# A change to a kernel

A Trainium2 kernel in raw Bass. Each change is traced through the code before it is run; then its result is given, and at the end why.

## The inputs

The reference program's inputs, by name, type and shape:

~~~text
L0_attn_x: float32 [8, 256, 256]
L0_attn_qkv_w: float32 [768, 256]
L0_attn_qkv_norm_w: float32 [256]
L0_attn_proj_w: float32 [256, 256]
L0_attn_proj_norm_w: float32 [256]
L0_attn_norm_w: float32 [256]
L0_attn_s: float32 [16]
L0_ffn_gate_w: float32 [256, 64]
L0_ffn_bias: float32 [64]
L0_ffn_w_gate: float32 [64, 256, 96]
L0_ffn_w_up: float32 [64, 256, 96]
L0_ffn_w_down: float32 [64, 96, 256]
L0_ffn_ws_gate: float32 [256, 96]
L0_ffn_ws_up: float32 [256, 96]
L0_ffn_ws_down: float32 [96, 256]
L0_c: float32 [8, 256]
L0_wmod: float32 [256, 1536]
~~~

## The kernel

This version passes the check below. Parts that the changes do not touch are left out, as marked.

~~~python
from contextlib import ExitStack
import concourse.bass as bass
from concourse import mybir
ALU = mybir.AluOpType
ACT = mybir.ActivationFunctionType
F32 = mybir.dt.float32
BF16 = mybir.dt.bfloat16
U32 = mybir.dt.uint32
AX_X = mybir.AxisListType.X
RADD = bass.bass_isa.ReduceOp.add
P = 128
B, N, C = 8, 256, 256
HEADS, HD = 16, 16
T = 128
NT = N // T
KC = C // P
HPJ = HEADS // KC
E, TOPK, F = 64, 6, 96
G, KG = 8, 4
EG = E // G
CAP = 2 * (256 * TOPK // E)
# ... lines 22 to 33 stand in the diff
QUADS = RING // 2
NBUF = 2
EPS_F = 1.1920928955078125e-07
EPS_LN = 1e-5
EPS_O = 1e-6
ROUTE_SCALE = 2.5
MAGIC = 12582912.0
ROUTE_STEPS = 17
OUT = -1.0e30
PICK = -2.0e30
def spread(ap, at, n):
    dims = [list(d) for d in ap.ap]
    dims.insert(at, [0, n])
    return bass.AP(ap.tensor, ap.offset, dims)
def seen(eng, sem, count):
    if isinstance(count, int) and count <= 0:
        return
    eng.wait_ge(sem, count)
def adaln_attention_moe(nc, x, qkv_w, qkv_norm_w, proj_w, proj_norm_w, norm_w, s, gate_w, bias,
                        w_gate, w_up, w_down, ws_gate, ws_up, ws_down, c, wmod, out):
    with ExitStack() as ctx:
        def sb(name, shape, dt=F32):
            return ctx.enter_context(nc.sbuf_tensor(name, shape, dt))
# ... lines 57 to 63 stand in the diff
        ones_bf = sb("ones_bf", [P, P], BF16)
        half_exp = sb("half_exp", [P, 2, 2])
        diff = sb("diff", [P, T])
        t_left = sb("t_left", [P, 1])
# ... lines 68 to 74 stand in the diff
        s_row = sb("s_row", [P, HEADS])
        s_part = sb("s_part", [P, KC])
        neg_s = sb("neg_s", [P, HEADS])
        neg_s_part = sb("neg_s_part", [P, KC])
        lam_q = sb("lam_q", [P, KC, T])
        lam_rev = sb("lam_rev", [P, HEADS])
        even_odd = sb("even_odd", [P, 2])
        head_block = sb("head_block", [P, P])
        w_qkv = sb("w_qkv", [P, KC, 3 * C])
        w_proj = sb("w_proj", [P, KC, C])
# ... lines 85 to 104 left out
        gb_all = sb("gb_all", [P, B, C])
# ... lines 106 to 110 left out
        z1 = sb("z1", [P, NT, C])
        hT = sb("hT", [P, KC, N])
        hsq = sb("hsq", [P, KC, N])
# ... lines 114 to 116 left out
        qT = sb("qT", [P, KC, N])
        k_eo = [sb(f"k_eo{i}", [P, KC, N]) for i in range(2)]
# ... lines 119 to 134 left out
        z2 = sb("z2", [P, NT, C])
        h2s = sb("h2s", [P, NT, C])
        h2row = [sb(f"h2row{i}", [P, NT, ROWW]) for i in range(2)]
        h2T = sb("h2T", [P, KC, N])
        pre = sb("pre", [P, B * NT, C])
# ... lines 140 to 148 left out
        g_pen = sb("g_pen", [P, NT, G])
        e_val = sb("e_val", [P, NT, E])
        e_best = sb("e_best", [P, NT, 8])
        e_rep = sb("e_rep", [P, NT, E])
        sel = sb("sel", [P, NT, E])
        sel_bf = sb("sel_bf", [P, NT, E], BF16)
        carry = sb("carry", [P, NT, E], BF16)
        w_raw = sb("w_raw", [P, NT, E])
        w_sum = sb("w_sum", [P, NT])
        w_rec = sb("w_rec", [P, NT])
# ... lines 159 to 164 stand in the diff
        s_h = sb("s_h", [F, N])
        sh_g = sb("sh_g", [P, NT, C])
        egu = sb("egu", [P, QUADS, 2, 4, KC, F])
        ed = sb("ed", [F, QUADS, 4, C])
# ... lines 169 to 176 stand in the diff
                            for i in range(XBUF // 2 - 2)]
        xr = [row_bufs[i // 2][:, i % 2] for i in range(XBUF)]
        xt = [attn[:, i].rearrange("p (k r) -> p k r", k=KC) for i in range(NBUF)]
        e_exp = [z1[:, i, 0:F] for i in range(NBUF)]
        e_gu = [z2[:, i, 0:F] for i in range(NBUF)]
        e_h = [h2s[:, i, 0:F] for i in range(NBUF)]
        e_ht = [s_h[:, 0:P], s_h[:, P:N]]
        e_out = ([oT[:, i].rearrange("p j t -> p (j t)") for i in range(NT)]
                 + [osq[:, i].rearrange("p j t -> p (j t)") for i in range(OBUF - NT)])
        flat = egu[:].rearrange("p a g e k f -> p (a g e k f)")
        qkv_raw = flat[:, 0:6 * C].rearrange("p (a c) -> p a c", a=6)
        proj_raw = flat[:, 6 * C:8 * C].rearrange("p (a c) -> p a c", a=2)
# ... lines 189 to 198 stand in the diff
        ps_b = ctx.enter_context(nc.psum_tensor("ps_b", [P, 512], F32))
        ps_c = ctx.enter_context(nc.psum_tensor("ps_c", [P, 512], F32))
        e_xt = [ps_a[:, 0:C], ps_b[:, 0:C]]
        e_gups = [ps_s[:, i, 0:2 * F] for i in range(NBUF)]
        e_hts = [ps_s[0:F, NBUF + i, 0:P] for i in range(NBUF)]
# ... lines 204 to 212 stand in the diff
        mk0 mk1 pv0 pv1 o_taken os_done f1 f5 f_ready proj_done attn_ready x2_ready ln2_ve ln2_rstd
# ... lines 214 to 231 stand in the diff
            with eng.Fori(0, (B - 4) // 2) as i:
                step(2 * i + 3, 1, i + 1, i + 1)
                step(2 * i + 4, 0, i + 2, i + 1)
            step(B - 1, 1, (B - 1) // 2, (B - 2) // 2)
            step(B, 0, B // 2, (B - 1) // 2)
            step(B + 1, 1, (B + 1) // 2, B // 2)
        def pair_steps(eng, step):
            for q in range(-1, 2):
                step(q, 0, q)
            turns = (PAIRS - 3) // RING
            with eng.Fori(0, turns) as i:
                for m in range(2, 2 + RING):
                    step(RING * i + m, i, m)
            for q in range(RING * turns + 2, PAIRS + 2):
# ... lines 246 to 253 left out
        def _(sp):
            sp.dma_start(c_sb[:], c).then_inc(S["ld_c"], 16)
            sp.dma_start(s_row[:], spread(s, 0, P)).then_inc(S["ld_small"], 16)
            for j in range(KC):
                for a in range(HPJ):
                    sp.dma_start(s_part[HD * a:HD * a + HD, j:j + 1], spread(s[HPJ * j + a:HPJ * j + a + 1], 0, HD)
                                 ).then_inc(S["ld_small"], 16)
            sp.dma_start(xa[:], x_t[0]).then_inc(S["ld_xa"], 16)
            sp.dma_start(gate_sb[:], gate_w.rearrange("(k p) e -> p k e", p=P)).then_inc(S["ld_gate"], 16)
            sp.dma_start(ws_gu[:, :, 0], ws_gate.rearrange("(k p) f -> p k f", p=P)).then_inc(S["ld_shared"], 16)
            sp.dma_start(ws_gu[:, :, 1], ws_up.rearrange("(k p) f -> p k f", p=P)).then_inc(S["ld_shared"], 16)
            sp.dma_start(ws_d[:], ws_down).then_inc(S["ld_shared"], 16)
            sp.wait_ge(S["c_zero"], 1)
            sp.dma_start(rows_dram.rearrange("(p r) c -> p (r c)", p=P).rearrange("p (a n) -> p a n", n=4 * ROWW),
                         spread(zeros, 1, ROWS // P // 4)).then_inc(S["st_zero"], 16)
            sp.wait_ge(S["m_rows"], 1)
            sp.dma_start(mod_dram, mod_rows[:]).then_inc(S["st_mod"], 16)
            sp.wait_ge(S["st_mod"], 16)
            sp.dma_start(gb_all[:], spread(mod_dram[:, 3 * C:4 * C], 0, P)).then_inc(S["ld_gb"], 16)
            sp.wait_ge(S["q_tp"], 1)
            sp.wait_ge(S["m_mm"], 1)
            def load_quad(r, slot):
                sp.dma_start(egu[:, slot, 0], wg_v[r]).then_inc(S[f"ld_quad{slot}"], 16)
                sp.dma_start(egu[:, slot, 1], wu_v[r]).then_inc(S[f"ld_quad{slot}"], 16)
                sp.dma_start(ed[:, slot], wd_v[r]).then_inc(S[f"ld_quad{slot}"], 16)
            def step(s, par, h, hp):
                if at_end(s, B):
                    return
                if not at_end(s, B - 1):
                    sp.wait_ge(S["z1_ready"], s + 1)
                    sp.dma_start(xa[:], x_t[s + 1]).then_inc(S["ld_xa"], 16)
                seen(sp, S["h2_ready"], s - 1)
                sp.dma_start(mod_b[par][:].rearrange("p a c -> p (a c)"),
                             spread(mod_dram[s, 0:3 * C], 0, P)).then_inc(S[f"ld_modb{par}"], 16)
                if before(s, 3):
                    for r in range(QUADS * s // 3, QUADS * (s + 1) // 3):
                        load_quad(r, r)
                seen(sp, S["x2_ready"], s)
                sp.dma_start(xres[:], x_t[s]).then_inc(S["ld_xres"], 16)
            token_steps(sp, step)
            for par in range(2):
                sp.wait_ge(S[f"st_rows{par}"], 16 * B // 2 * NT * TOPK)
            def load_rows(d, buf):
                sp.dma_start(row_bufs[buf], rows_v[d]).then_inc(S[f"ld_xr{buf}"], 16)
            for d in range(XBUF // 2):
                load_rows(d, d)
            for d in range(XBUF // 2, PAIRS // 2):
                first = 2 * d - XBUF
                sp.wait_ge(S["xtp"], first + 2)
                sp.wait_ge(S["put_row"], first + 2)
                load_rows(d, d % (XBUF // 2))
                if first // 2 + QUADS < PAIRS // 2:
                    sp.wait_ge(S["dnp"], first + 2)
# ... lines 307 to 328 stand in the diff
            last_row = g.to_reg(ROWS - 1)
            g.memset(zeros, 0.0).then_inc(S["c_zero"], 1)
            g.memset(ident[:], 0.0)
            g.memset(upper[:], 1.0)
            g.memset(head_block[:], 1.0)
            g.memset(half_exp[:, 0], -0.5)
            g.memset(half_exp[:, 1], 0.5)
            g.memset(y_zeros[:], 0.0)
            for i in range(2):
                g.memset(v_eo[i][:], 0.0)
            g.memset(carry[:], 0.0)
            g.memset(stat_w[:], 1.0)
# ... lines 341 to 352 stand in the diff
                   allow_small_or_imprecise_dtypes=True).then_inc(S["c_fill"], 1)
            pool.wait_ge(S["c_fill"], 1)
            g.affine_select(out=ident[:], in_=ident[:], pattern=[[-1, P]], compare_op=ALU.not_equal, fill=1.0,
                            base=0, channel_multiplier=1)
            g.affine_select(out=upper[:], in_=upper[:], pattern=[[1, P]], compare_op=ALU.is_ge, fill=0.0,
                            base=-1, channel_multiplier=-1)
            hb = head_block[:].rearrange("p (g e) -> p g e", e=HD)
            g.affine_select(out=hb, in_=hb, pattern=[[-HD, HPJ], [0, HD]], compare_op=ALU.is_ge, fill=0.0,
                            base=0, channel_multiplier=1).then_inc(S["c_shape"], 1)
            pool.wait_ge(S["c_shape"], 1)
            g.affine_select(out=hb, in_=hb, pattern=[[HD, HPJ], [0, HD]], compare_op=ALU.is_ge, fill=0.0,
                            base=HD - 1, channel_multiplier=-1).then_inc(S["c_shape"], 1)
            pool.wait_ge(S["q_abs"], 1)
            g.partition_all_reduce(abs_all[:], abs_sum[:], P, RADD).then_inc(S["q_all"], 1)
            pool.wait_ge(S["c_decay0"], 1)
            dv = decay[:].rearrange("p r j q t -> p (r j q) t")
            g.affine_select(out=dv, in_=dv, pattern=[[0, HEADS], [1, T]], compare_op=ALU.is_ge, fill=0.0,
                            base=0, channel_multiplier=-1).then_inc(S["c_decay"], 1)
# ... lines 371 to 373 left out
            def settle(at):
                return g.tensor_tensor(pool_pad[:, at:at + 1], half_exp[:, 0, 0:1], half_exp[:, 0, 0:1], ALU.add)
            def dispatch(b, par, tile):
                if tile == 0:
# ... lines 378 to 380 left out
                    settle(par)
                for j in range(TOPK):
                    g.indirect_dma_start(
                        out=rows_dram, out_offset=bass.IndirectOffsetOnAxis(ap=slot_ix[par][:, tile, j:j + 1], axis=0),
                        in_=h2row[par][:, tile, :], in_offset=None, bounds_check=last_row,
                        oob_is_err=False).then_inc(S[f"st_rows{par}"], 16)
            def step(s, par, h, hp):
# ... lines 388 to 395 left out
                if not before(s, 1) and not at_end(s, B + 1):
# ... lines 397 to 399 left out
                    g.tensor_tensor(h2s[:], z2[:], spread(mod_b[1 - par][:, 2], 1, NT), ALU.mult).then_inc(S["h2_mul"], 1)
                    pool.wait_ge(S["h2_mul"], s)
                    seen(pool, S["h2t_done"], s - 2)
                    seen(pool, S[f"st_rows{1 - par}"], 16 * NT * TOPK * hp)
                    g.tensor_tensor(h2row[1 - par][:, :, 0:C], h2s[:], spread(mod_b[1 - par][:, 1], 1, NT),
                                    ALU.add).then_inc(S["h2_ready"], 1)
                if not before(s, 2):
                    for tile in range(NT):
                        dispatch(s - 2, par, tile)
            pool.wait_ge(S["ln1_ve"], 1)
            g.tensor_tensor(rstd1[:], ve1[:], half_exp[:, 0], ALU.pow).then_inc(S["ln1_rstd"], 1)
# ... lines 411 to 454 stand in the diff
            a.dma_start(qkv_raw, qkv_w.rearrange("(a p) c -> p a c", p=P)).then_inc(S["ld_qkvw"], 16)
            a.dma_start(proj_raw, proj_w.rearrange("(a p) c -> p a c", p=P)).then_inc(S["ld_projw"], 16)
            a.dma_start(wmod_sb, wmod.rearrange("(k p) n -> p k n", p=P)).then_inc(S["ld_wmod"], 16)
            for i, w in enumerate((qkv_norm_w, norm_w, proj_norm_w)):
                a.dma_start(norm_cols[:, i], w.rearrange("(k p) -> p k", p=P),
                            allow_slow_non_contiguous=True).then_inc(S["ld_norms"], 16)
            a.dma_start(bias_row[:], spread(bias, 0, P)).then_inc(S["ld_norms"], 16)
            def copy(out_, in_, scale=1.0):
                return a.activation(out_, in_, ACT.Copy, scale=scale)
            act.wait_ge(S["ld_c"], 16)
            a.activation(c_sig[:], c_sb[:], ACT.Exp, scale=-1.0).then_inc(S["m_exp"], 1)
            act.wait_ge(S["c_neg"], 1)
            for h in range(HEADS):
                last = a.activation(decay[:, h % 8 // 2, h // 8, h % 2], diff[:], ACT.Exp, scale=neg_s[:, h:h + 1])
            last.then_inc(S["c_decay0"], 1)
            for j in range(KC):
                a.activation(lam_q[:, j], trow[:], ACT.Exp, scale=neg_s_part[:, j:j + 1])
            a.activation(lam_rev[:], neg_s[:], ACT.Exp, scale=t_left[:, 0:1]).then_inc(S["c_lam"], 1)
            def norm1_out(b, par):
# ... lines 474 to 477 left out
                for j in range(KC):
                    last = a.activation(hT[:, j], ps_a[:, N * j:N * j + N], ACT.Identity,
                                        scale=mod_cur[par][:, 2 + j:3 + j], bias=mod_cur[par][:, j:j + 1])
                last.then_inc(S["hT_ready"], 1)
                for j in range(KC):
                    last = a.activation(hsq[:, j], ps_a[:, N * j:N * j + N], ACT.Square,
                                        scale=mod_cur[par][:, 2 + j:3 + j], bias=mod_cur[par][:, j:j + 1])
                last.then_inc(S["hsq_ready"], 1)
            def step(s, par, h, hp):
# ... lines 487 to 493 stand in the diff
                    copy(qT[:].rearrange("p j t -> p (j t)"), ps_a[:]).then_inc(S["q_taken"], 1)
                    act.wait_ge(S["k_done"], s + 1)
                    for i in range(2):
                        last = copy(k_eo[i][:].rearrange("p j t -> p (j t)"), ps_b[:], even_odd[:, i:i + 1])
                    last.then_inc(S["k_taken"], 1)
                    act.wait_ge(S["v_done"], s + 1)
                    act.wait_ge(S["rr2_ready"], s + 1)
                    copy(v_full[:], ps_c[:, 0:C], rr2[:, 0:1])
                    for tile in range(NT):
# ... lines 503 to 511 left out
                    copy(oT[:].rearrange("p i j t -> p (i j t)"), ps_o[:])
                    a.activation(osq[:].rearrange("p i j t -> p (i j t)"), ps_o[:], ACT.Square).then_inc(S["o_taken"], 1)
                if has_prev:
                    act.wait_ge(S["lg_done"], s)
                    seen(act, S["r1"], s - 1)
                    a.activation(r_exp[:].rearrange("p i e -> p (i e)"), ps_b[:, 0:NT * E], ACT.Exp,
                                 scale=-1.0).then_inc(S["lg_exp"], 1)
                if not at_end(s, B - 1):
                    norm1_out(s + 1, 1 - par)
                if has_prev:
# ... lines 522 to 531 stand in the diff
                    a.activation(e_exp[m % NBUF], e_gups[m % NBUF][:, 0:F], ACT.Tanh,
                                 scale=0.5).then_inc(S["ge_exp"], 1)
                if not before(q, 1) and not at_end(q, PAIRS + 1):
                    act.wait_ge(S["htp"], q)
                    copy(e_ht[(m - 1) % NBUF], e_hts[(m - 1) % NBUF]).then_inc(S["ht_taken"], 1)
                if not before(q, 2):
                    n = m % NBUF
                    act.wait_ge(S["dnp"], q - 1)
                    act.wait_ge(S["wcol_ready"], q - 1)
                    act.wait_ge(S["e_free"], q - 1 + (WBUF - OBUF))
# ... lines 542 to 547 stand in the diff
            def settle():
                v.memset(pad[:], 0.0)
            def norm_stats(b, x_, bn, mv, ve, pre_):
                for i in range(NT):
                    last = v.bn_stats(bn[:, i], x_[:, i])
                last.then_inc(S[pre_ + "_step"], 1)
                dve.wait_ge(S[pre_ + "_step"], 2 * b + 1)
                settle()
                for i in range(NT):
                    last = v.bn_aggr(mv[:, i], bn[:, i])
                last.then_inc(S[pre_ + "_step"], 1)
                dve.wait_ge(S[pre_ + "_step"], 2 * b + 2)
                v.tensor_scalar(ve[:], mv[:, :, 1], EPS_LN, None, ALU.add).then_inc(S[pre_ + "_ve"], 1)
            def norm_apply(b, x_, mv, rstd, z, pre_, z_sem):
                dve.wait_ge(S[pre_ + "_rstd"], b + 1)
                for i in range(NT):
                    last = v.tensor_scalar(z[:, i], x_[:, i], mv[:, i, 0:1], rstd[:, i:i + 1], ALU.subtract, ALU.mult)
                last.then_inc(S[z_sem], 1)
            def norm1_stats(b):
                dve.wait_ge(S["ld_xa"], 16 * (b + 1))
                norm_stats(b, xa, bn1, mv1, ve1, "ln1")
            def norm1_apply(b, par):
                seen(dve, S["xt_done"], b)
                norm_apply(b, xa, mv1, rstd1, z1, "ln1", "z1_ready")
# ... lines 572 to 574 left out
            v.tensor_scalar(c_sig[:], c_sig[:], 1.0, None, ALU.add).then_inc(S["prologue_step"], 1)
# ... lines 576 to 580 left out
            v.tensor_reduce(abs_sum[:, 0:1], qkv_raw, mybir.AxisListType.XY, ALU.add, apply_absolute_value=True)
            dve.wait_ge(S["ld_projw"], 16)
            v.tensor_reduce(abs_sum[:, 1:2], proj_raw, mybir.AxisListType.XY, ALU.add,
                            apply_absolute_value=True).then_inc(S["q_abs"], 1)
            dve.wait_ge(S["m_tp"], 1)
            v.tensor_copy(c_cols[:].rearrange("p k b -> p (k b)"), ps_o[:, 0:KC * B]).then_inc(S["m_ct"], 1)
            dve.wait_ge(S["ld_small"], 16 * (1 + HEADS))
            dve.wait_ge(S["ld_norms"], 16 * 4)
            dve.wait_ge(S["c_fill"], 1)
            v.tensor_scalar(neg_s[:], s_row[:], -1.0, None, ALU.mult)
# ... lines 591 to 596 stand in the diff
            v.tensor_scalar(even_odd[:, 0:1], part_bit[:], -1.0 / HD, 1.0, ALU.mult, ALU.add)
            v.tensor_tensor(q_scale[:, 0], norm_cols[:, 1], norm_cols[:, 1], ALU.mult).then_inc(S["prologue_step"], 1)
            dve.wait_ge(S["prologue_step"], 4)
            v.tensor_scalar(stat_w[:, :, 1], q_scale[:, 0], EPS_F, None, ALU.add)
            v.tensor_tensor(q_scale[:, 1], norm_cols[:, 1], norm_cols[:, 2], ALU.mult).then_inc(S["c_misc"], 1)
            dve.wait_ge(S["q_all"], 1)
            v.tensor_scalar(w_mean[:, 0:1], abs_all[:, 0:1], 1.0 / (3 * C * C), 1e-5, ALU.mult, ALU.max)
            v.tensor_scalar(w_mean[:, 1:2], abs_all[:, 1:2], 1.0 / (C * C), 1e-5, ALU.mult,
                            ALU.max).then_inc(S["prologue_step"], 1)
            dve.wait_ge(S["prologue_step"], 5)
            v.reciprocal(w_inv[:], w_mean[:]).then_inc(S["prologue_step"], 1)
            dve.wait_ge(S["c_misc"], 1)
# ... lines 609 to 611 left out
            v.tensor_scalar(qkv_raw, qkv_raw, w_inv[:, 0:1], MAGIC, ALU.mult, ALU.add)
            v.tensor_scalar(proj_raw, proj_raw, w_inv[:, 1:2], MAGIC, ALU.mult, ALU.add).then_inc(S["prologue_step"], 1)
            dve.wait_ge(S["prologue_step"], 7)
            v.tensor_scalar(qkv_raw, qkv_raw, MAGIC, 1.0, ALU.subtract, ALU.min)
            v.tensor_scalar(proj_raw, proj_raw, MAGIC, 1.0, ALU.subtract, ALU.min).then_inc(S["prologue_step"], 1)
# ... lines 617 to 623 left out
            v.tensor_scalar(mc[:, 2 * B:4 * B], ps_o[:, 64 + 2 * B:64 + 4 * B], 1.0, None, ALU.add).then_inc(S["m_cols"], 1)
# ... lines 625 to 637 left out
            v.tensor_scalar(mod_rows[:, 2 * C:3 * C], mod_rows[:, 2 * C:3 * C], 1.0, None, ALU.add)
# ... lines 639 to 642 left out
            v.tensor_scalar(sign_rows[:], sign_rows[:], 1.0, None, ALU.subtract).then_inc(S["prologue_step"], 1)
# ... lines 644 to 647 left out
            def rms(b, par):
                dve.wait_ge(S["kt_done"], b + 1)
                v.tensor_scalar(rr_t[:], ps_a[:, C:C + NT], 1.0 / C, EPS_F, ALU.mult, ALU.add).then_inc(S["rr_a"], 1)
# ... lines 651 to 655 left out
                v.tensor_tensor(k_lam[:].rearrange("p (h d) -> p h d", d=HD),
                                ps_a[:, 0:C].rearrange("p (h d) -> p h d", d=HD), spread(lam_rev[:], 2, HD),
# ... lines 658 to 660 left out
            def state_block(b):
                dve.wait_ge(S["kv_done"], b + 1)
                seen(dve, S["pv1"], b)
                v.tensor_tensor(state[:], ps_b[:, 0:KC * P].rearrange("p (j m) -> p j m", j=KC),
                                spread(head_block[:], 1, KC), ALU.mult).then_inc(S["state_ready"], 1)
            def out_norms(b, par):
# ... lines 667 to 671 left out
                v.tensor_scalar(fin[:, 2], fin[:, 1], EPS_F * EPS_O, None, ALU.add).then_inc(S["factor_step"], 1)
# ... lines 673 to 676 left out
            def residual(b, par, hb):
# ... lines 678 to 685 left out
                dve.wait_ge(S["ld_xres"], 16 * (b + 1))
                v.tensor_tensor(x2[par][:], attn[:], xres[:], ALU.add).then_inc(S["x2_ready"], 1)
# ... lines 688 to 697 left out
            def router_scores(b):
                dve.wait_ge(S["lg_exp"], b + 1)
                v.tensor_scalar(r_den[:], r_exp[:], 1.0, None, ALU.add).then_inc(S["r1"], 1)
# ... lines 701 to 703 left out
                v.tensor_tensor(r_sc[:], r_sig[:], spread(bias_row[:], 1, NT), ALU.add).then_inc(S["route"], 1)
# ... lines 705 to 710 left out
            def router_choice(b, par):
                dve.wait_ge(S["route"], ROUTE_STEPS * b + 3)
                v.tensor_tensor(g_sum[:, :, 0:G], g_top[:, :, 0].rearrange("p (i g) -> p i g", i=NT),
                                g_top[:, :, 1].rearrange("p (i g) -> p i g", i=NT), ALU.add).then_inc(S["route"], 1)
                dve.wait_ge(S["route"], ROUTE_STEPS * b + 4)
                settle()
# ... lines 717 to 722 left out
                settle()
# ... lines 724 to 729 left out
                v.tensor_scalar(g_pen[:], g_pick[:], -OUT, OUT, ALU.mult, ALU.add).then_inc(S["route"], 1)
                dve.wait_ge(S["route"], ROUTE_STEPS * b + 9)
                r4 = r_sc[:].rearrange("p i (g e) -> p i g e", g=G)
                v.tensor_tensor(e_val[:].rearrange("p i (g e) -> p i g e", g=G), r4, spread(g_pen[:], 3, EG),
                                ALU.add).then_inc(S["route"], 1)
                dve.wait_ge(S["route"], ROUTE_STEPS * b + 10)
                settle()
# ... lines 737 to 740 left out
                v.memset(e_best[:, :, TOPK:8], OUT).then_inc(S["route"], 1)
                dve.wait_ge(S["route"], ROUTE_STEPS * b + 12)
                settle()
# ... lines 744 to 747 left out
                v.scalar_tensor_tensor(out=sel[:].rearrange("p i (g e) -> p i g e", g=G),
                                       in0=e_rep[:].rearrange("p i (g e) -> p i g e", g=G), scalar=1.5 * OUT,
                                       in1=spread(g_pick[:], 3, EG), op0=ALU.is_lt, op1=ALU.mult
# ... lines 751 to 756 left out
                v.tensor_tensor(carry[:, 1], carry[:, 0], sel_bf[:, 0], ALU.add).then_inc(S["carry_ready"], 1)
                dve.wait_ge(S["route"], ROUTE_STEPS * b + 15)
                v.tensor_reduce(w_sum[:], w_raw[:], AX_X, ALU.add).then_inc(S["route"], 1)
# ... lines 760 to 763 left out
                for i in range(NT):
                    last = v.tensor_scalar(h2row[par][:, i, C:KEYS], w_raw[:, i], w_rec[:, i:i + 1], ROUTE_SCALE,
                                           ALU.mult, ALU.mult)
                last.then_inc(S["w_ready"], 1)
            def shared(b):
                dve.wait_ge(S["sg_exp"], b + 1)
                v.scalar_tensor_tensor(out=s_gu[:], in0=s_exp[:], scalar=1.0, in1=ps_c[0:F, 0:N], op0=ALU.add,
                                       op1=ALU.mult).then_inc(S["sg1"], 1)
                dve.wait_ge(S["sg1"], b + 1)
                v.scalar_tensor_tensor(out=s_h[:], in0=s_gu[:], scalar=0.5, in1=ps_c[0:F, N:2 * N], op0=ALU.mult,
                                       op1=ALU.mult).then_inc(S["sh_ready"], 1)
            def shared_out(b, par):
                dve.wait_ge(S["dn_done"], b + 1)
                dve.wait_ge(S["ld_gb"], 16)
                v.tensor_tensor(sh_g[:], ps_b[:].rearrange("p (i c) -> p i c", i=NT), spread(gb_all[:, b], 1, NT),
                                ALU.mult).then_inc(S["sh_gated"], 1)
                dve.wait_ge(S["sh_gated"], b + 1)
                v.tensor_tensor(pre[:, bass.ds(NT * b, NT)], sh_g[:], x2[par][:], ALU.add).then_inc(S["pre_ready"], 1)
            def slots(b, par):
                dve.wait_ge(S["pos_done"], b + 1)
                pos = ps_c[:, 0:NT * E].rearrange("p (i e) -> p i e", i=NT)
                v.scalar_tensor_tensor(out=keep[:], in0=pos, scalar=float(CAP), in1=sel[:], op0=ALU.is_lt,
                                       op1=ALU.mult)
                v.tensor_tensor(row_key[:], spread(row_base[:], 1, NT), pos, ALU.subtract).then_inc(S["slot_step"], 1)
                v.tensor_tensor(carry[:, 0], carry[:, 1], sel_bf[:, 1], ALU.add)
                dve.wait_ge(S["slot_step"], 3 * b + 1)
                v.tensor_tensor(key[:], keep[:], row_key[:], ALU.mult).then_inc(S["slot_step"], 1)
# ... lines 791 to 801 stand in the diff
                has_prev = not before(s, 1) and not at_end(s, B + 1)
                has_two = not before(s, 2)
                if has_two:
                    router_scores(s - 2)
                if nxt:
                    norm1_stats(s + 1)
                if has_two:
                    shared(s - 2)
                if has_prev:
                    out_norms(s - 1, 1 - par)
# ... lines 812 to 823 left out
                if has_prev:
                    seen(dve, S["h2_mul"], s - 1)
                    norm_apply(s - 1, x2[1 - par], mv2, rstd2, z2, "ln2", "z2_ready")
# ... lines 827 to 831 left out
            dve.wait_ge(S["c_lam"], 1)
            dve.wait_ge(S["c_shape"], 2)
            dve.wait_ge(S["c_decay"], 1)
            dve.wait_ge(S["st_zero"], 16)
            token_steps(dve, step)
            def pair_step(q, i, m):
                if not at_end(q, PAIRS - 1):
# ... lines 839 to 842 left out
                if not before(q, 0) and not at_end(q, PAIRS):
                    n = m % NBUF
                    dve.wait_ge(S["ge_exp"], q + 1)
                    v.scalar_tensor_tensor(out=e_gu[n], in0=e_exp[n], scalar=1.0, in1=e_gups[n][:, 0:F],
                                           op0=ALU.add, op1=ALU.mult).then_inc(S["silu_step"], 1)
                    dve.wait_ge(S["silu_step"], q + 1)
                    v.scalar_tensor_tensor(out=e_h[n], in0=e_gu[n], scalar=0.5, in1=e_gups[n][:, F:2 * F],
                                           op0=ALU.mult, op1=ALU.mult).then_inc(S["gh_ready"], 1)
                if not at_end(q, PAIRS - 1):
                    x, w = (m + 1) % XBUF, (m + 1) % WBUF
                    dve.wait_ge(S["e_free"], q + 2)
# ... lines 854 to 875 stand in the diff
            pe.wait_ge(S["m_silu"], 1)
            pe.wait_ge(S["c_shape"], 2)
            for k in range(KC):
                last = mm.transpose(ps_o[:, B * k:B * k + B], c_sb[:, P * k:P * k + P], ident[0:B, 0:B])
            last.then_inc(S["m_tp"], 1)
            pe.wait_ge(S["m_ct"], 1)
            pe.wait_ge(S["ld_wmod"], 16)
            for i in range(4):
                for k in range(KC):
                    mm.matmul(ps_o[:, 64 + B * i:64 + B * i + B], wmod_sb[:, k, P * i:P * i + P], c_cols[:, k],
# ... lines 886 to 891 left out
            def norm1_transpose(b):
# ... lines 893 to 896 left out
                for j in range(KC):
                    for i in range(NT):
                        last = mm.transpose(ps_a[:, N * j + T * i:N * j + T * i + T], z1[:, i, P * j:P * j + P], ident[:])
# ... lines 900 to 913 left out
            pe.wait_ge(S["c_misc"], 1)
            pe.wait_ge(S["ld_gate"], 16)
            pe.wait_ge(S["ld_shared"], 48)
            def project_qkv(b):
                pe.wait_ge(S["hT_ready"], b + 1)
                pe.wait_ge(S["hsq_ready"], b + 1)
                for j in range(KC):
                    for k in range(KC):
                        last = mm.matmul(ps_a[:, N * j:N * j + N], w_qkv[:, k, P * j:P * j + P], hT[:, k],
# ... lines 923 to 926 left out
                for j in range(KC):
                    for k in range(KC):
                        last = mm.matmul(ps_b[:, N * j:N * j + N], w_qkv[:, k, C + P * j:C + P * j + P], hT[:, k],
# ... lines 930 to 1002 left out
            def norm2_transpose(b, par):
                pe.wait_ge(S["h2_ready"], b + 1)
                for j in range(KC):
                    for i in range(NT):
                        last = mm.transpose(ps_a[:, N * j + T * i:N * j + T * i + T], h2row[par][:, i, P * j:P * j + P],
# ... lines 1008 to 1018 left out
            def gate_up(b):
                pe.wait_ge(S["attn_ready"], b + 1)
                seen(pe, S["slots_ready"], b)
                for g_ in range(2):
                    for k in range(KC):
                        last = mm.matmul(ps_c[0:F, N * g_:N * g_ + N], ws_gu[:, k, g_], h2T[:, k],
# ... lines 1025 to 1072 left out
            def pair_step(q, i, m):
                if not at_end(q, PAIRS - 1):
# ... lines 1075 to 1079 left out
                    for k in range(KC):
                        last = mm.transpose(e_xt[n][:, P * k:P * k + P], xr[x][:, k:C:KC], ident[:])
                    last.then_inc(S["xtp"], 1)
                if not before(q, 0) and not at_end(q, PAIRS):
                    n, slot = m % NBUF, m % RING
                    pe.wait_ge(S["xt_taken"], q + 1)
                    if slot % 2 == 0:
                        pe.wait_ge(S[f"ld_quad{slot // 2}"], 48 * (turn(i, m, RING) + 1))
                    for half in range(2):
                        rows = slice(SLOTS * half, SLOTS * half + SLOTS)
                        for k in range(KC):
                            last = mm.matmul(e_gups[n][rows].rearrange("p (g f) -> p g f", f=F), xt[n][:, k, rows],
                                             egu[:, slot // 2, :, 2 * (slot % 2) + half, k],
                                             start=(k == 0), stop=(k == KC - 1))
                    last.then_inc(S["gup"], 1)
                if not before(q, 1) and not at_end(q, PAIRS + 1):
# ... lines 1096 to 1098 left out
                if not before(q, 2):
                    n, slot = m % NBUF, (m - 2) % RING
                    pe.wait_ge(S["ht_taken"], q - 1)
                    for half in range(2):
                        rows = slice(SLOTS * half, SLOTS * half + SLOTS)
                        last = mm.matmul(e_dn[n][rows, :], e_ht[n][:, rows], ed[:, slot // 2, 2 * (slot % 2) + half], start=True, stop=True)
# ... lines 1105 to 1109 left out
def kernel(**inputs):
# ... lines 1111 to 1115 left out
    for name in _INS:
        a = np.ascontiguousarray(inputs[name])
        arrays[f"in_{name}"] = a
        args.append(nc.dram_tensor(f"in_{name}", a.shape, mybir.dt.from_np(a.dtype), kind="ExternalInput").ap())
    args.append(nc.dram_tensor("out", (B, N, C), F32, kind="ExternalOutput").ap())
# ... lines 1121 to 1123 left out
~~~

## The check

Each version is built for the chip and then run in the instruction-level simulator with its race detector on. The run must end, and the outputs must be finite and agree with the reference within bounds. A version can fail by a data race, a semaphore race, a deadlock, NaN or inf, wrong values, a read of memory that it has not written, or a refusal by the build. The simulator fills memory that was never written with NaN and refuses most reads of bytes that still belong to an earlier tile. The race detector takes semaphore waits and drains, with what follows from them, as order. Queue order serves between TensorE's matmuls and transposes, except in the row-tile case below; on another engine it does not order a compute instruction's write after an earlier compute instruction's read, whatever the distance. It also counts as data races, when nothing orders them, two engines on one PSUM bank and 32-partition quadrant, reads included; two matmuls from different row tiles of one tiling mode into one bank and quadrant; and two Pool instructions in which different Q7 cores both read or both write the same 16 partitions, the cores being counted from each operand's start partition. A wait on an engine's compute instruction covers its earlier compute instructions. Most reads of SBUF or PSUM bytes last written under another tensor's name are refused, padding included.

## Change 1, to the kernel above

~~~diff
--- before.py
+++ after.py
@@ -22,12 +22,14 @@
 SLOTS = 64
 ROWS = E * SLOTS
 KEYS = C + E
-TKEY = KEYS + 8
-ROWW = 336
-YROWS = B * N * TOPK
+TKEY = KEYS
+ROWW = 324
+TOKENS = B * N
+SIDES = 2
+YROWS = SIDES * TOKENS
+FAR = 16384
 PAIRS = E // 2
 RING = 16
-YBUF = 4
 WBUF = 8
 OBUF = 4
 XBUF = 8
@@ -57,7 +59,7 @@
         def sem(name):
             return ctx.enter_context(nc.semaphore(name))
         rows_dram = nc.dram_tensor("rows_dram", [ROWS, ROWW], F32, kind="Internal").ap()
-        y_dram = nc.dram_tensor("y_dram", [YROWS, C], F32, kind="Internal").ap()
+        y_dram = nc.dram_tensor("y_dram", [YROWS + P, C], F32, kind="Internal").ap()
         mod_dram = nc.dram_tensor("mod_dram", [B, 4 * C], F32, kind="Internal").ap()
         ident = sb("ident", [P, P])
         upper = sb("upper", [P, P], BF16)
@@ -68,7 +70,8 @@
         part_ix = sb("part_ix", [P, 1], U32)
         part_bit = sb("part_bit", [P, 1], U32)
         y_zeros = sb("y_zeros", [P, C])
-        slot_key = sb("slot_key", [P, PAIRS])
+        side_base = sb("side_base", [P, SIDES // 2])
+        no_token = sb("no_token", [P, 1])
         token_key = sb("token_key", [P, B * NT])
         trow = sb("trow", [P, T])
         decay = sb("decay", [P, 4, KC, 2, T])
@@ -159,6 +162,7 @@
         keep = sb("keep", [P, NT, E])
         row_key = sb("row_key", [P, NT, E])
         key = sb("key", [P, NT, E])
+        top_key = sb("top_key", [P, NT, 8])
         slot_ix = [sb(f"slot_ix{i}", [P, NT, 8], U32) for i in range(2)]
         s_exp = sb("s_exp", [F, N])
         s_gu = sb("s_gu", [F, N])
@@ -169,8 +173,6 @@
         pad = sb("pad", [P, 1])
         pool_pad = sb("pool_pad", [P, 5])
         wcol = [sb(f"wcol{i}", [P, 1]) for i in range(WBUF)]
-        larger = sb("larger", [P, 8])
-        rank = sb("rank", [P, 1])
         y_row = [sb(f"y_row{i}", [P, 1], U32) for i in range(WBUF)]
         spare = scm[:].rearrange("p r j q t -> p (r j q t)")
         row_bufs = [h[:] for h in h2row] + [spare[:, NT * ROWW * i:NT * ROWW * (i + 1)].rearrange("p (n c) -> p n c", n=NT)
@@ -189,10 +191,8 @@
         wmod_sb = flat[:, 8 * C:20 * C].rearrange("p (k n) -> p k n", k=2)
         abs_rows, sign_rows = h2s[0:B], z2[0:B]
         zeros = scm[:].rearrange("p r j q t -> p (r j q t)")[:, 0:4 * ROWW]
-        y_in = [flat[:, TOPK * C * i:TOPK * C * (i + 1)] for i in range(YBUF)]
-        ysum = [z1[:, i] for i in range(2)]
-        ygb = [h2s[:, i] for i in range(2)]
-        yout = [z2[:, i] for i in range(2)]
+        y_in = [flat[:, SIDES * NT * C * b:SIDES * NT * C * (b + 1)].rearrange("p (a i c) -> p a i c", a=SIDES, c=C)
+                for b in range(B)]
         ps_s = ctx.enter_context(nc.psum_tensor("ps_s", [P, 4, 512], F32))
         ps_o = ctx.enter_context(nc.psum_tensor("ps_o", [P, 512], F32))
         ps_a = ctx.enter_context(nc.psum_tensor("ps_a", [P, 512], F32))
@@ -204,9 +204,8 @@
         e_dn = [ps_c[:, 0:C], ps_o[:, 0:C]]
         names = """
         prologue_step ln1_step ln2_step silu_step slot_step factor_step route ld_small ld_norms ld_c ld_wmod ld_qkvw
-        ld_projw ld_gate ld_shared ld_xa ld_xres ld_modb0 ld_modb1 ld_gb e_free st_fill ld_y0 ld_y1
-        ld_y2 ld_y3 ld_xr0 ld_xr1 ld_xr2 ld_xr3 st_mod st_zero st_rows0 st_rows1 st_put0 st_put1
-        st_put2 st_put3 st_y0 st_y1 c_zero c_fill c_shape c_neg c_decay0 c_decay c_lam c_misc q_abs
+        ld_projw ld_gate ld_shared ld_xa ld_xres ld_modb0 ld_modb1 ld_gb e_free st_fill ld_xr0 ld_xr1 ld_xr2 ld_xr3 st_mod st_zero st_rows0 st_rows1 st_put0 st_put1
+        st_put2 st_put3 st_out c_zero c_fill c_shape c_neg c_decay0 c_decay c_lam c_misc q_abs
         q_all q_tern q_tp q_sc q_w m_exp m_silu m_tp m_ct m_mm m_cols m_rows0 m_rows ln1_ve ln1_rstd
         z1_ready xt_done mod_cur_ready hT_ready hsq_ready q_done q_taken k_done k_taken v_done
         v_taken kt_done rr_a rr2_ready a16_ready klam_ready qlam_ready kv_done state_ready sc0 sc1
@@ -214,18 +213,18 @@
         z2_ready h2_mul h2_ready h2t_done h2T_ready lg_done lg_exp r1 selbf_ready w_ready
         carry_ready gu_done sg_exp sg1 sh_ready dn_done sh_gated pre_ready pos_done slots_ready xtp
         xt_taken wcol_ready gup ge_exp gh_ready htp ht_taken dnp e_evac settled put_step put_row
-        rank_step y_sum y_gb y_out
-        """.split() + [f"ld_quad{i}" for i in range(QUADS)]
+        y_sum y_gb y_out
+        """.split() + [f"ld_quad{i}" for i in range(QUADS)] + [f"ld_y{b}" for b in range(B)]
         S = {n: sem(n) for n in names}
         block = ctx.enter_context(nc.Block())
         x_t = x.rearrange("b (i p) c -> b p i c", p=P)
-        out_t = out.rearrange("b (i p) c -> (b i) p c", p=P)
+        out_t = out.rearrange("b (i p) c -> b p i c", p=P)
         wg_v = w_gate.rearrange("(r e) (p k) f -> r p e k f", e=4, k=KC)
         wu_v = w_up.rearrange("(r e) (p k) f -> r p e k f", e=4, k=KC)
         wd_v = w_down.rearrange("(r e) f c -> r f e c", e=4)
         rows_v = rows_dram.rearrange("(r n p) c -> r p n c", p=P, n=2)
-        fill_v = y_dram.rearrange("(b p r) c -> b p (r c)", b=B, p=P).rearrange("b p (a n) -> b p a n", n=C)
-        y_v = y_dram.rearrange("(t p j) c -> t p (j c)", p=P, j=TOPK)
+        fill_v = y_dram[0:YROWS].rearrange("(b p r) c -> b p (r c)", b=B, p=P).rearrange("b p (a n) -> b p a n", n=C)
+        y_v = y_dram[0:YROWS].rearrange("(a b i p) c -> b p a i c", a=SIDES, b=B, p=P)
         def token_steps(eng, step):
             for s in range(3):
                 step(s, s % 2, s // 2, max(s - 1, 0) // 2)
@@ -307,22 +306,13 @@
                     load_quad(first // 2 + QUADS, first // 2 % QUADS)
             for n in range(OBUF):
                 sp.wait_ge(S[f"st_put{n}"], 16 * PAIRS // OBUF)
-            def load_y(t, buf):
-                sp.dma_start(y_in[buf], y_v[t]).then_inc(S[f"ld_y{buf}"], 16)
-            def store_out(t, i):
-                sp.wait_ge(S["y_out"], t + 1)
-                sp.dma_start(out_t[t], yout[i]).then_inc(S[f"st_y{i}"], 16)
-            for t in range(YBUF):
-                load_y(t, t)
-            with sp.Fori(0, B * NT // YBUF - 1) as i:
-                for m in range(YBUF):
-                    sp.wait_ge(S["y_sum"], YBUF * i + (m + 1))
-                    load_y(YBUF * i + (m + YBUF), m)
-                    store_out(YBUF * i + m, m % NT)
-            for t in range(B * NT - YBUF, B * NT):
-                store_out(t, t % NT)
-            for i in range(NT):
-                sp.wait_ge(S[f"st_y{i}"], 16 * B + 16)
+            for b in range(0, B, 2):
+                for a in range(SIDES):
+                    sp.dma_start(y_in[b][:, a], y_v[b][:, a]).then_inc(S[f"ld_y{b}"], 16)
+            for b in range(B):
+                sp.wait_ge(S["y_out"], b + 1)
+                sp.dma_start(out_t[b], y_in[b][:, 0]).then_inc(S["st_out"], 16)
+            sp.wait_ge(S["st_out"], 16 * B)
         @block.gpsimd
         def _(pool):
             g = nc.gpsimd
@@ -341,12 +331,12 @@
             g.iota(part_ix[:], pattern=[[0, 1]], base=0, channel_multiplier=1)
             g.iota(t_left[:], pattern=[[0, 1]], base=T, channel_multiplier=-1, allow_small_or_imprecise_dtypes=True)
             g.iota(trow[:], pattern=[[1, T]], base=0, channel_multiplier=0, allow_small_or_imprecise_dtypes=True)
-            g.iota(slot_key[:], pattern=[[-P, PAIRS]], base=ROWS, channel_multiplier=-1,
+            g.iota(no_token[:], pattern=[[0, 1]], base=YROWS, channel_multiplier=1,
                    allow_small_or_imprecise_dtypes=True)
-            g.iota(token_key[:], pattern=[[-P * TOPK, B * NT]], base=YROWS, channel_multiplier=-TOPK,
+            g.iota(token_key[:], pattern=[[P, B * NT]], base=-FAR, channel_multiplier=1,
                    allow_small_or_imprecise_dtypes=True)
             for i in range(2):
-                g.memset(h2row[i][:, :, TKEY:ROWW], 0.0)
+                g.memset(h2row[i][:, :, TKEY + 1:ROWW], 0.0)
             g.iota(row_base[:], pattern=[[-SLOTS, E]], base=ROWS, channel_multiplier=0,
                    allow_small_or_imprecise_dtypes=True)
             g.iota(diff[:], pattern=[[1, T]], base=0, channel_multiplier=-1,
@@ -411,44 +401,23 @@
             pool.wait_ge(S["st_zero"], 16)
             pool.wait_ge(S["c_lam"], 1)
             token_steps(pool, step)
-            last_y = g.to_reg(YROWS - 1)
-            pool.wait_ge(S["st_fill"], 16 * B)
-            def put(q, n, w, last_n):
+            last_y = g.to_reg(YROWS + P - 1)
+            pool.wait_ge(S["st_fill"], 16 * (B + 1))
+            def put(q):
+                n = q % OBUF
                 pool.wait_ge(S["put_row"], q + 1)
                 pool.wait_ge(S["e_evac"], q + 1)
                 seen(pool, S["put_step"], q)
                 settle(2).then_inc(S["put_step"], 1)
-                g.indirect_dma_start(out=y_dram, out_offset=bass.IndirectOffsetOnAxis(ap=y_row[w][:, 0:1], axis=0),
-                                     in_=e_out[n], in_offset=None, bounds_check=last_y,
-                                     oob_is_err=False).then_inc(S[f"st_put{n}"], 16)
-                if last_n is not None:
-                    pool.wait_ge(S[f"st_put{(n + 1) % OBUF}"], last_n)
+                before_it = q - SIDES // 2
+                if before_it >= 0:
+                    pool.wait_ge(S[f"st_put{before_it % OBUF}"], 16 * (before_it // OBUF + 1))
                     pool.sem_inc(S["e_free"], 1)
-            for q in range(OBUF - 1):
-                put(q, q, q, None)
-            turns = (PAIRS - OBUF) // WBUF
-            with pool.Fori(0, turns) as i:
-                for m in range(OBUF - 1, OBUF - 1 + WBUF):
-                    put(WBUF * i + m, m % OBUF, m % WBUF, 16 * (WBUF // OBUF * i + (m + 1) // OBUF))
-            for q in range(WBUF * turns + OBUF - 1, PAIRS):
-                put(q, q % OBUF, q % WBUF, 16 * ((q + 1) // OBUF))
-            def gate(t, b, i):
-                pool.wait_ge(S["y_sum"], t + 1)
-                pool.wait_ge(S["settled"], 2 * t + 1)
-                settle(4).then_inc(S["settled"], 1)
-                g.tensor_tensor(ygb[i], ysum[i], gb_all[:, b], ALU.mult).then_inc(S["y_gb"], 1)
-                pool.wait_ge(S["y_gb"], t + (NT + 1))
-                pool.wait_ge(S[f"st_y{i}"], 16 * b + 16)
-                pool.wait_ge(S["settled"], 2 * t + 2)
-                settle(4).then_inc(S["settled"], 1)
-                g.tensor_tensor(yout[i], ygb[i], pre[:, t], ALU.add).then_inc(S["y_out"], 1)
-            for i in range(NT):
-                pool.sem_inc(S[f"st_y{i}"], 16)
-            pool.sem_inc(S["settled"], 1)
-            pool.sem_inc(S["y_gb"], NT)
-            with pool.Fori(0, B) as b:
-                for i in range(NT):
-                    gate(NT * b + i, b, i)
+                g.indirect_dma_start(out=y_dram, out_offset=bass.IndirectOffsetOnAxis(ap=y_row[q % WBUF][:, 0:1], axis=0),
+                                     in_=e_out[n], in_offset=None, bounds_check=last_y, oob_is_err=True,
+                                     compute_op=ALU.add).then_inc(S[f"st_put{n}"], 16)
+            for q in range(PAIRS):
+                put(q)
         @block.scalar
         def _(act):
             a = nc.scalar
@@ -487,7 +456,7 @@
                 has_prev = not before(s, 1) and not at_end(s, B + 1)
                 cur = not at_end(s, B)
                 if cur:
-                    a.dma_start(fill_v[s], spread(y_zeros[:], 1, N * TOPK // P)).then_inc(S["st_fill"], 16)
+                    a.dma_start(fill_v[s], spread(y_zeros[:], 1, N * SIDES // P)).then_inc(S["st_fill"], 16)
                 if cur:
                     act.wait_ge(S["q_done"], s + 1)
                     seen(act, S["qlam_ready"], s)
@@ -522,10 +491,17 @@
                     act.wait_ge(S["gu_done"], s)
                     seen(act, S["sg1"], s - 1)
                     a.activation(s_exp[:], ps_c[0:F, 0:N], ACT.Tanh, scale=0.5).then_inc(S["sg_exp"], 1)
+            act.wait_ge(S["c_fill"], 1)
+            a.dma_start(y_dram[YROWS:YROWS + P], y_zeros[:]).then_inc(S["st_fill"], 16)
             norm1_out(0, 0)
             act.wait_ge(S["c_misc"], 1)
-            act.wait_ge(S["c_fill"], 1)
             token_steps(act, step)
+            def load_y():
+                for n in range(OBUF):
+                    act.wait_ge(S[f"st_put{n}"], 16 * PAIRS // OBUF)
+                for b in range(1, B, 2):
+                    for i in range(SIDES):
+                        a.dma_start(y_in[b][:, i], y_v[b][:, i]).then_inc(S[f"ld_y{b}"], 16)
             def pair_step(q, i, m):
                 if not before(q, 0) and not at_end(q, PAIRS):
                     act.wait_ge(S["gup"], q + 1)
@@ -542,6 +518,7 @@
                     copy(e_out[(m - 2) % OBUF], e_dn[n], wcol[(m - 2) % WBUF][:, 0:1]).then_inc(S["e_evac"], 1)
             act.sem_inc(S["e_free"], WBUF)
             pair_steps(act, pair_step)
+            load_y()
         @block.vector
         def _(dve):
             v = nc.vector
@@ -591,6 +568,9 @@
             v.tensor_scalar(neg_s_part[:], s_part[:], -1.0, None, ALU.mult)
             v.tensor_scalar(diff[:], diff[:], 0.0, None, ALU.max).then_inc(S["c_neg"], 1)
             v.memset(ones_bf[:], 1.0)
+            for i in range(SIDES // 2):
+                for half in range(2):
+                    v.memset(side_base[SLOTS * half:SLOTS * half + SLOTS, i:i + 1], float(FAR + (2 * i + half) * TOKENS))
             v.tensor_scalar(part_bit[:], part_ix[:], HD, None, ALU.bitwise_and).then_inc(S["prologue_step"], 1)
             dve.wait_ge(S["prologue_step"], 3)
             v.tensor_scalar(even_odd[:, 1:2], part_bit[:], 1.0 / HD, None, ALU.mult)
@@ -791,11 +771,11 @@
                 dve.wait_ge(S["slot_step"], 3 * b + 2)
                 settle()
                 for i in range(NT):
-                    last = v.max(h2row[par][:, i, KEYS:TKEY], key[:, i])
+                    last = v.max(top_key[:, i], key[:, i])
                 last.then_inc(S["slot_step"], 1)
                 dve.wait_ge(S["slot_step"], 3 * b + 3)
                 v.tensor_copy(h2row[par][:, :, TKEY], token_key[:, bass.ds(NT * b, NT)])
-                v.tensor_scalar(slot_ix[par][:], h2row[par][:, :, KEYS:TKEY], -1.0, float(ROWS), ALU.mult,
+                v.tensor_scalar(slot_ix[par][:], top_key[:], -1.0, float(ROWS), ALU.mult,
                                 ALU.add).then_inc(S["slots_ready"], 1)
             def step(s, par, h, hp):
                 cur, nxt = not at_end(s, B), not at_end(s, B - 1)
@@ -854,22 +834,19 @@
                     for half in range(2):
                         rows = slice(SLOTS * half, SLOTS * half + SLOTS)
                         e = 2 * q + (2 + half)
-                        v.tensor_copy(wcol[w][rows], xr[x][rows, bass.ds(C + e, 1)])
-                    v.tensor_tensor(larger[:], xr[x][:, KEYS:TKEY], spread(slot_key[:, q + 1], 1, 8),
-                                    ALU.is_gt).then_inc(S["wcol_ready"], 1)
-                    dve.wait_ge(S["wcol_ready"], q + 2)
-                    v.tensor_reduce(rank[:], larger[:], AX_X, ALU.add).then_inc(S["rank_step"], 1)
-                    dve.wait_ge(S["rank_step"], q + 2)
-                    v.scalar_tensor_tensor(out=y_row[w][:], in0=rank[:], scalar=float(YROWS),
-                                           in1=xr[x][:, TKEY:TKEY + 1], op0=ALU.add,
-                                           op1=ALU.subtract).then_inc(S["put_row"], 1)
+                        last = v.tensor_copy(wcol[w][rows], xr[x][rows, bass.ds(C + e, 1)])
+                    last.then_inc(S["wcol_ready"], 1)
+                    side = (m + 1) % (SIDES // 2)
+                    v.tensor_scalar(y_row[w][:], xr[x][:, TKEY:TKEY + 1], side_base[:, side:side + 1], no_token[:, 0:1],
+                                    ALU.add, ALU.min).then_inc(S["put_row"], 1)
             pair_steps(dve, pair_step)
-            with dve.Fori(0, B * NT // YBUF) as i:
-                for m in range(YBUF):
-                    dve.wait_ge(S[f"ld_y{m}"], 16 * i + 16)
-                    dve.wait_ge(S["y_gb"], YBUF * i + (m + 1))
-                    v.tensor_reduce(ysum[m % NT], y_in[m].rearrange("p (j c) -> p c j", c=C), AX_X,
-                                    ALU.add).then_inc(S["y_sum"], 1)
+            for b in range(B):
+                dve.wait_ge(S[f"ld_y{b}"], 16 * SIDES)
+                v.tensor_tensor(y_in[b][:, 0], y_in[b][:, 0], y_in[b][:, 1], ALU.add).then_inc(S["y_sum"], 1)
+                dve.wait_ge(S["y_sum"], b + 1)
+                v.tensor_tensor(y_in[b][:, 0], y_in[b][:, 0], spread(gb_all[:, b], 1, NT), ALU.mult).then_inc(S["y_gb"], 1)
+                dve.wait_ge(S["y_gb"], b + 1)
+                v.tensor_tensor(y_in[b][:, 0], y_in[b][:, 0], pre[:, NT * b:NT * b + NT], ALU.add).then_inc(S["y_out"], 1)
         @block.tensor
         def _(pe):
             mm = nc.tensor
~~~

### Trace

1. The diff, hunk by hunk.
- Constants: `TKEY = KEYS` (320), `ROWW = 324`, `TOKENS` 2048, `SIDES` 2, `YROWS` 4096, `FAR` 16384; `YBUF` goes.
- `y_dram` becomes 4224 rows.
- `slot_key`, `larger` and `rank` go; `side_base` [P,1], `no_token` [P,1] and `top_key` [P,NT,8] come.
- `y_in` becomes eight views of `egu`; `ysum`, `ygb` and `yout` go.
- Semaphores: `ld_y4..7` and `st_out` come; `st_y0/1` and `rank_step` go.
- `out_t`, `fill_v` and `y_v` are reshaped.
- SP: even-batch y loads and the output stores.
- Pool: iotas, pad memset, an unrolled `put` with an accumulating DMA; `gate` removed.
- ACT: smaller fills, one extra fill, odd-batch y loads.
- DVE: `side_base` memsets, `top_key` in `slots`, a shorter `y_row` computation, a new tail.

2. Row layout. Does every column of `h2row` get written before the scatter? Columns 0:256 come from the Pool add, 256:320 from the `C:KEYS` scale, 320 from `tensor_copy(h2row[par][:, :, TKEY], ...)`, and 321:324 from the memset. All 324 are covered. The zero fill has 4096/128 = 32 rows per partition, in 8 groups of 4*324 = 1296 elements. `zeros` spans 1296 elements of `scm`, and the two spare row buffers also end at 2*2*324 = 1296, less than the previous 1344. This fits.

3. `top_key` is single-buffered where the old target alternated with `par`. Can `v.max` of batch b overwrite it while the `tensor_scalar` of b-1 still reads it? Before `v.max`, DVE waits `slot_step` 3b+2, incremented by the `key` product of batch b. That product is issued on DVE after the `tensor_scalar` of b-1, and a wait on a compute instruction covers the engine's earlier compute instructions. For b=1 the wait is 5, met only after batch 0's three increments and two of batch 1. The read of `top_key` in batch b waits for 3b+3. Both directions are closed.

4. Index arithmetic. `token_key` = -16384 + 128t + p, t = 2b+i. `side_base` is 16384 on partitions 0..63 and 18432 on 64..127. A filled row gives token in the lower half and token+2048 in the upper, at most 4095, below `no_token` = 4096+p, so `min` keeps it. An empty row holds 0, giving 16384 or 18432, and `min` picks 4096+p, at most 4223, equal to `last_y`. No index goes out of bounds, and all values are exact in fp32.

The pointer scalars are both F32, so they share a dtype, as the Trainium skill's vector-operand page requires for two scalars. `side` = (m+1) % 1 = 0. `side_base` is memset on DVE before the `prologue_step` 3 wait, which covers it. `no_token` is written on Pool before the instruction that increments `c_fill`, and DVE waits `c_fill`. Both are written before use.

5. Does one accumulating DMA name a destination twice? The Trainium skill's DMA page says duplicates inside one accumulate lose additions. Each expert receives a token at most once; its two experts are separated by 2048 rows, and empty slots use a distinct 4096+p per partition. Indices are unique within each put.

6. The same page says another accumulate to the same bytes must wait for full completion. A token may be in pairs 3 and 4. In `put(q)`, `before_it = q-1`. Put 0 waits for nothing earlier. Put 1 waits `st_put0` 16. Put 4 waits `st_put3` 16, put 5 waits `st_put0` 32, and put 31 waits `st_put2` 16*(30//4+1) = 128. Each count is the total then issued on that semaphore, so only the intended DMA can meet it. Two puts are never in flight together.

7. Is the accumulate's destination initialised? `fill_v[s]` covers 4096/(8*128) = 4 rows per partition, matching `spread(..., N * SIDES // P)` = 4. Eight fills plus rows 4096:4224 give nine DMAs, and Pool waits 16*9. The extra fill reads `y_zeros` after `c_fill`, which follows its memset on Pool. Moving the ACT wait ahead of `norm1_out` creates no cycle: ACT has already waited `c_neg`, whose DVE producer waited `c_fill`.

Accumulate and indirect both belong on the Pool queue, where this DMA is issued. Source and destination are F32, so no cast occurs.

8. `e_free` changes its rate. ACT adds 8; put q (q≥1) adds 1 after put q-1 completes, so a value 8+c proves puts 0..c-1 complete. Evacuating pair r waits r+5, so c ≥ r-3: pair 4 needs put 0 and pair 31 needs puts 0..27, the last of which is the previous user of `e_out[r % 4]`. DVE for pair r waits r+1, so c ≥ r-7: pair 8 needs put 0 before rewriting `y_row[0]`. The `wcol` slot is also safe, since put 0 followed `e_evac` 1.

Can this deadlock? Evacuation 4 needs put 1 to be reached, which needs evacuation 1 and put 0. Pair 31 needs c = 28, supplied at put 28. It advances. Pool cannot add before ACT's 8, because it waits `e_evac`.

9. The DVE waits on `wcol_ready` and `rank_step` are gone. Did anything else depend on them? `y_row` now has one instruction and no intermediate. `wcol_ready` is incremented by the second half's copy, which covers the first. `load_rows` waits `put_row`, which covers the copies too. Rewriting `e_gu[n]` at pair q after the read at q-2 is covered by `silu_step` q, waited at pair q-1 after that read was issued. Rewriting `e_h[n]` follows `ge_exp` q+1; ACT issued that after waiting `htp` q-1, which covers the transpose of pair q-2. The order remains without the removed waits.

10. The y loads. `y_v` maps row a*2048 + b*256 + i*128 + p, with i inferred as 2, the same numbering as step 4. The views end at 8*1024 = 8192 elements, and `egu` has 8*2*4*2*96 = 12288. Views are disjoint by batch. Could expert weights still be in use? SP and ACT each wait all four `st_put` at 16*8 = 128. Put 31 followed `e_evac` 32, which followed `dnp` 32, issued after the last gate/up matmul on TensorE; the Trainium skill states that matmuls complete in order. PE also waited for each weight load. Bytes stay under the name `egu`.

Even batches get 32 on their own `ld_y` from SP and odd ones 32 from ACT. DVE waits 32, the full count, so no partial completion can pass.

11. The tail. For each b, DVE adds the sides, waits `y_sum` b+1, multiplies by the gate, waits `y_gb` b+1, and adds `pre` in place. Those waits order each in-place rewrite. `pre` and `gb_all` were finished long before: earlier DVE self-waits cover `pre`, and `ld_gb` was waited. Shapes are all [P,2,256]. SP waits `y_out` b+1 before storing view b; nothing rewrites it, and `out_t` uses the same (i p) order. `st_out` ends at 128, as waited. `settled`, now without its Pool users here, has no printed wait left behind in the removed block.

12. Routed sum: even experts land on side 0, odd ones on side 1, and the sum of the two sides equals the former sum of six terms. Unused rows have zero weight and go to the extra rows. Semaphores grow by two and SBUF barely changes.

13. Weighing. No fault was found. The riskiest new access is the read-modify-write of `y_dram`; it is closed by `pool.wait_ge(S[f"st_put{before_it % OBUF}"], 16 * (before_it // OBUF + 1))` and by the unique indices. The remaining doubt is the builder's handling of `compute_op` with `oob_is_err=True`, which the printed lines do not show. The forecast is a pass.

Verdict before the run: it passes the check (chance of passing: 88 in 100).

### Result

The version passed the check.

## Why change 1 passed

A near version failed with a data race:

~~~text
RaceCondition: Serialization hazard (Pool instruction with Q7 core 4 writing SBUF partitions 64-79 then Pool instruction with Q7 core 0 writing SBUF partitions 64-79): the earlier instruction is Pool instruction #19 and engine Pool is only synchronized with Pool instructions through #4 when the current instruction issues; two Q7 cores both reading, or both writing, the same 16 SBUF partitions at the same time can corrupt data and hang the Pool engine (seen on trn2 hardware). Make the Pool engine wait for the earlier instruction's completion before it issues the current one.
Earlier instruction:
[cut]
~~~

From that version to this one:

~~~diff
--- before.py
+++ after.py
@@ -332,7 +332,4 @@
             g.iota(t_left[:], pattern=[[0, 1]], base=T, channel_multiplier=-1, allow_small_or_imprecise_dtypes=True)
             g.iota(trow[:], pattern=[[1, T]], base=0, channel_multiplier=0, allow_small_or_imprecise_dtypes=True)
-            for i in range(SIDES // 2):
-                for half in range(2):
-                    g.memset(side_base[SLOTS * half:SLOTS * half + SLOTS, i:i + 1], float(FAR + (2 * i + half) * TOKENS))
             g.iota(no_token[:], pattern=[[0, 1]], base=YROWS, channel_multiplier=1,
                    allow_small_or_imprecise_dtypes=True)
@@ -572,4 +569,7 @@
             v.tensor_scalar(diff[:], diff[:], 0.0, None, ALU.max).then_inc(S["c_neg"], 1)
             v.memset(ones_bf[:], 1.0)
+            for i in range(SIDES // 2):
+                for half in range(2):
+                    v.memset(side_base[SLOTS * half:SLOTS * half + SLOTS, i:i + 1], float(FAR + (2 * i + half) * TOKENS))
             v.tensor_scalar(part_bit[:], part_ix[:], HD, None, ALU.bitwise_and).then_inc(S["prologue_step"], 1)
             dve.wait_ge(S["prologue_step"], 3)
~~~

The easiest place to break was where `side_base` is filled. It needs one value on partitions 0–63 and another on 64–127, so one memset starts at partition 64.

In the near version both were `g.memset(side_base[SLOTS * half:...])` on Pool, among constant writes with no wait between them. Cores are counted from the operand's start, a rule that comes from the message and the check. The half starting at 64 therefore has core 0 writing 64–79. The message reports exactly that against an earlier Pool write in which core 4 writes 64–79, as an operand starting at partition 0 does. The later instruction is the `half = 1` memset, the only write among the differing lines that starts at partition 64. The earlier is #19, likely the preceding full-height `iota` of `trow`, though the message is cut. Pool had synchronised only through #4. This hazard is real on trn2.

In this version `v.memset(side_base[...])` runs on VectorE, which has no Q7 cores, so the rule does not apply. The value is still ready in time: the `part_bit` instruction after the memsets increments `prologue_step`, and `dve.wait_ge(S["prologue_step"], 3)` covers them long before `y_row` reads `side_base`. The remaining new Pool constant write, the `no_token` iota, starts at partition 0 like its neighbours.

The trace in hindsight. The forecast was right. Steps 4 to 8 carried the pass: unique indices, at most 4223; one put in flight, put 31 waiting `st_put2` for 128; nine fills awaited; `e_free` giving c ≥ r-3. Recounting gives the same figures.

The gap is the hazard the near run showed. Step 4 places the `side_base` memsets on DVE and closes their visibility, but never asks whether a start at partition 64 is safe for the engine chosen. Step 13 names the `y_dram` accumulate as riskiest instead. Its open doubt, `compute_op` with `oob_is_err=True`, is settled for the build and simulator; a chip was not run.

To carry over. When a change fills a constant by partition halves, check the engine: on Pool, a write starting at partition 64 beside unwaited full-height writes starting at 0 puts two Q7 cores on the same 16 partitions, so it needs a wait that covers the earlier write, an explicit drain, or another engine.
